# A change to a kernel

A Trainium2 kernel in Tile for eight cores. Each change is traced through the code before it is run; then its result is given, and at the end why.

## The inputs

From the reference program:

~~~python
kernel_name = 'mk_seq_preln_d1_jaxref_r4_bfd567'
~~~

The reference program's inputs, by name, type and shape, before any split over the cores:

~~~text
L0_attn_x: bfloat16 [2, 2048, 512]
L0_attn_CQ_w: bfloat16 [128, 512]
L0_attn_CQ_b: bfloat16 [128]
L0_attn_CQC_w: bfloat16 [0, 128]
L0_attn_CQC_b: bfloat16 [0]
L0_attn_CQR_w: bfloat16 [128, 512]
L0_attn_CQR_b: bfloat16 [128]
L0_attn_CKV_w: bfloat16 [128, 512]
L0_attn_CKV_b: bfloat16 [128]
L0_attn_CKR_w: bfloat16 [128, 512]
L0_attn_CKR_b: bfloat16 [128]
L0_attn_CKC_w: bfloat16 [0, 128]
L0_attn_CKC_b: bfloat16 [0]
L0_attn_CV_w: bfloat16 [128, 128]
L0_attn_CV_b: bfloat16 [128]
L0_attn_OUT_w: bfloat16 [512, 128]
L0_attn_OUT_b: bfloat16 [512]
L0_ffn_gate_w: bfloat16 [8, 512]
L0_ffn_w1: bfloat16 [8, 512, 352]
L0_ffn_w2: bfloat16 [8, 352, 512]
L0_ffn_w3: bfloat16 [8, 512, 352]
L0_ffn_sw1: bfloat16 [512, 352]
L0_ffn_sw2: bfloat16 [352, 512]
L0_ffn_sw3: bfloat16 [512, 352]
~~~

## The kernel

This version passes the check below.

~~~python
import numpy as np
from contextlib import ExitStack
import concourse.bass as bass
from concourse import mybir
from concourse.masks import make_identity
F = mybir.dt.float32
B = mybir.dt.bfloat16
E = mybir.EngineType
A = mybir.ActivationFunctionType
ALU = mybir.AluOpType
AX = mybir.AxisListType
GROUP = [list(range(8))]
H = 352
HP = 384
CAP = 64
I32 = mybir.dt.int32
SHIFT = 280.0
BOUND2 = 313600.0
NORM2 = 900.0
FORCE = 0
def input_shard_spec():
    return {"L0_attn_x": ("core_a", ("core_b", "hbm"), None)}
def rope_tables():
    inv = 1.0 / 10000.0 ** (np.arange(0, 128, 2, dtype=np.float32) / np.float32(128))
    ang = np.arange(2048, dtype=np.float32)[None, :] * inv.astype(np.float32)[:, None]
    ang = np.concatenate([ang, ang], 0).astype(np.float64)
    sign = np.where(np.arange(128) < 64, -1.0, 1.0)[:, None]
    return np.stack([np.cos(ang), np.sin(ang) * sign], 1).astype(np.float32)
def kernel(tc, ins, outs):
    nc = tc.nc
    g = {k.replace("L0_attn_", "").replace("L0_ffn_", ""): v for k, v in ins.items()}
    out = outs[0]
    tab = nc.inline_tensor(rope_tables().reshape(128, 4096), name="rope_tab")
    augr = np.zeros((2, 16, 4096), np.float32)
    augr[0, 0], augr[1, 0] = -SHIFT, 1.0
    aug = nc.inline_tensor(augr.reshape(32, 4096), name="aug_rows")
    pid = nc.gpsimd.partition_id()
    sh0 = (pid % 4) * 512
    SYNC = mybir.DependencyInfo(mybir.DependencyClass.Sync, mybir.DependencyReason.DATA)
    def after(later, earlier):
        tc.add_manual_dep(later.ins, earlier.ins.name, SYNC, reason="order")
    with ExitStack() as es:
        sb = es.enter_context(tc.sbuf_pool(name="sb", bufs=1))
        wk = es.enter_context(tc.sbuf_pool(name="wk", bufs=2))
        pS = es.enter_context(tc.psum_pool(name="pS", bufs=2))
        pA = es.enter_context(tc.psum_pool(name="pA", bufs=1))
        pH = es.enter_context(tc.psum_pool(name="pH", bufs=3))
        xs = sb.tile([128, 4, 512], B, name="xs")
        xv = g["x"][0].rearrange("(j p) d -> p j d", p=128)
        for j in (0, 2):
            nc.sync.dma_start(out=xs[:, j : j + 2, :], in_=xv[:, j : j + 2, :])
        wnat = sb.tile([128, 3, 512], B, name="wnat", tag="t_wnat")
        for i, n in enumerate(("CKR_w", "CQR_w", "CKV_w")):
            nc.sync.dma_start(out=wnat[:, i, :], in_=g[n][:, :])
        zer = sb.tile([128, 512], B, name="zer")
        nc.vector.memset(zer[:], 0.0)
        mhalf = sb.tile([128, 1], F, name="mhalf")
        nc.vector.memset(mhalf[:], -0.5)
        ones = sb.tile([1, 128], B, name="ones")
        nc.vector.memset(ones[:], 1.0)
        warm = sb.tile([128, 2], F, name="warm")
        nc.scalar.activation(warm[:, 0:1], mhalf[:], A.Gelu)
        ident = sb.tile([128, 128], B, name="ident")
        make_identity(nc, ident[:])
        cs = sb.tile([128, 2, 512], F, name="cs", tag="t_cs")
        nc.gpsimd.dma_start(out=cs[:], in_=tab[:, :].rearrange("p (t s) -> p t s", t=2)[:, :, bass.ds(sh0, 512)])
        rows = sb.tile([1, 1024], B, name="rows")
        for i, n in enumerate(("CKR_b", "CQR_b", "CKV_b", "CV_b")):
            nc.sync.dma_start(out=rows[:, 128 * i : 128 * i + 128], in_=g[n].rearrange("(o p) -> o p", o=1))
        cvn = sb.tile([128, 128], B, name="cvn")
        nc.sync.dma_start(out=cvn[:], in_=g["CV_w"][:, :])
        nc.sync.dma_start(out=rows[:, 512:1024], in_=g["OUT_b"].rearrange("(o p) -> o p", o=1))
        own = sb.tile([128, 4, 128], B, name="own")
        nc.sync.dma_start(out=own[:], in_=g["OUT_w"].rearrange("(k p) c -> p k c", p=128))
        gwn = sb.tile([8, 512], B, name="gwn")
        nc.sync.dma_start(out=gwn[:], in_=g["gate_w"][:, :])
        QT = sb.tile([64, 8, 512], B, name="QT")
        KT = sb.tile([64, 8, 512], B, name="KT")
        def norm(src, dst):
            st = wk.tile([128, 6], F, name="st")
            mv = wk.tile([128, 2], F, name="mv")
            rs = wk.tile([128, 1], F, name="rs")
            nc.vector.bn_stats(st[:], src)
            nc.vector.bn_aggr(mv[:], st[:])
            nc.vector.tensor_scalar(rs[:], mv[:, 1:2], 1e-5, None, op0=ALU.add)
            p = nc.gpsimd.tensor_tensor(rs[:], rs[:], mhalf[:], op=ALU.pow)
            nc.vector.tensor_scalar(dst, src, mv[:, 0:1], rs[:], op0=ALU.subtract, op1=ALU.mult)
            return p
        def tr(n):
            return pH.tile([128, n, 128], B, name="tr", tag="h")
        dummy = pA.tile([128, 512], F, name="dummy", tag="acc")
        def keep_busy(n, rhs):
            for _ in range(n):
                nc.tensor.matmul(dummy[:], zer[:, 0:128], rhs, start=True, stop=True)
        keep_busy(10, zer[:])
        wT = sb.tile([128, 5, 4, 128], B, name="wT", tag="t_wT")
        for i in range(3):
            t = tr(4)
            for k in range(4):
                nc.tensor.transpose(t[:, k], wnat[:, i, k * 128 : (k + 1) * 128], ident[:])
            nc.scalar.copy(wT[:, i], t[:])
            if i < 2:
                nc.scalar.copy(wT[:, 3 + i, :, 0:64], t[:, :, 64:128])
                nc.scalar.copy(wT[:, 3 + i, :, 64:128], t[:, :, 0:64])
            keep_busy(2, wnat[:, i])
        xnT = sb.tile([128, 4, 512], B, name="xnT", tag="t_xnT")
        for j in range(4):
            xn = wk.tile([128, 512], B, name="xn")
            lastpow = norm(xs[:, j, :], xn[:])
            t = tr(4)
            for k in range(4):
                nc.tensor.transpose(t[:, k], xn[:, k * 128 : (k + 1) * 128], ident[:])
            last = (nc.vector.tensor_copy if j % 2 else nc.scalar.copy)(xnT[:, :, j * 128 : (j + 1) * 128], t[:])
            keep_busy(3, xn[:])
        for t, r, v in ((KT, 16, 1), (QT, 16, 0), (KT, 48, 1), (QT, 48, 0)):
            m = 8 if r == 16 else 4
            after(nc.gpsimd.dma_start(out=t[r : r + 16, 0:m], in_=aug[16 * v : 16 * v + 16, 0 : 512 * m].rearrange("o (a f) -> o a f", f=512)), lastpow)
        bp = pH.tile([128, 5], F, name="bp", tag="h")
        for i in range(3):
            nc.tensor.matmul(bp[:, i : i + 1], rows[:, 128 * i : 128 * i + 128], ones[:, 0:1], start=True, stop=True)
        for i in range(2):
            nc.tensor.matmul(bp[0:64, 3 + i : 4 + i], rows[:, 128 * i + 64 : 128 * i + 128], ones[:, 0:1], start=True, stop=True)
            nc.tensor.matmul(bp[64:128, 3 + i : 4 + i], rows[:, 128 * i : 128 * i + 64], ones[:, 0:1], start=True, stop=True)
        bias = sb.tile([128, 5], F, name="bias")
        nc.scalar.copy(bias[:], bp[:])
        cvT = sb.tile([128, 128], B, name="cvT")
        t = tr(1)
        nc.tensor.transpose(t[:, 0], cvn[:], ident[:])
        nc.scalar.copy(cvT[:], t[:, 0])
        def proj(*idx):
            p = pS.tile([128, 2, 512], F, name="pp", tag="s")
            for q, i in enumerate(idx):
                for k in range(4):
                    nc.tensor.matmul(p[:, q], wT[:, i, k], xnT[:, k], start=k == 0, stop=k == 3)
            return p
        hm = sb.tile([128, 8], B, name="hm")
        nc.gpsimd.memset(hm[:], 1.0)
        nc.gpsimd.affine_select(out=hm[:], in_=hm[:], pattern=[[-16, 8]], compare_op=ALU.is_ge, fill=0.0, base=0, channel_multiplier=1)
        nc.gpsimd.affine_select(out=hm[:], in_=hm[:], pattern=[[16, 8]], compare_op=ALU.is_ge, fill=0.0, base=15, channel_multiplier=-1)
        qk = sb.tile([128, 2, 512], B, name="qk")
        gelus = []
        ckv = sb.tile([128, 512], B, name="ckv")
        for i in range(2):
            pp = proj(i, 3 + i)
            tt = wk.tile([128, 2, 512], F, name="tt", tag="big")
            nc.vector.scalar_tensor_tensor(tt[:, 0], pp[:, 0], bias[:, i : i + 1], cs[:, 0], op0=ALU.add, op1=ALU.mult)
            nc.vector.scalar_tensor_tensor(tt[:, 1], pp[:, 1], bias[:, 3 + i : 4 + i], cs[:, 1], op0=ALU.add, op1=ALU.mult)
            nc.vector.tensor_tensor(tt[:, 0], tt[:, 0], tt[:, 1], op=ALU.add)
            gelus.append(nc.scalar.activation(qk[:, i], tt[:, 0], A.Gelu))
        keep_busy(14, qk[:, 1])
        p = proj(2)
        gelus.append(nc.scalar.activation(ckv[:], p[:, 0], A.Gelu, bias=bias[:, 2:3]))
        vs = sb.tile([128, 8, 4, 32], B, name="vs")
        nc.gpsimd.memset(vs[:, :, :, 16:32], 0.0)
        nc.gpsimd.memset(vs[:, :, :, 16:17], 1.0)
        pv = pH.tile([128, 4, 128], F, name="pv", tag="h")
        for j in range(4):
            nc.tensor.matmul(pv[:, j], ones[:], rows[:, 384:512], start=True, stop=False)
            nc.tensor.matmul(pv[:, j], ckv[:, j * 128 : (j + 1) * 128], cvT[:], start=False, stop=True)
        nc.vector.tensor_copy(vs[:, :, :, 0:16], pv[:].rearrange("p j (s c) -> p s j c", c=16))
        sq = sb.tile([128, 2, 512], B, name="sq")
        nc.vector.tensor_tensor(sq[:], qk[:], qk[:], op=ALU.mult)
        nb = pH.tile([128, 2, 8, 4], F, name="nb", tag="h")
        for i in range(2):
            for j in range(4):
                nc.tensor.matmul(nb[:, i, :, j], sq[:, i, j * 128 : j * 128 + 128], hm[:], start=True, stop=True)
        nc.vector.tensor_reduce(vs[:, :, 0, 17:19].rearrange("p s i -> p i s"), nb[:], axis=AX.X, op=ALU.max)
        w = nc.scalar.activation(warm[:, 1:2], mhalf[:], A.Exp)
        for i in gelus:
            after(w, i)
        Va = sb.tile([128, 8, 4, 32], B, name="Va")
        with tc.collective(replica_groups=GROUP, shared_outs=[QT[0:16], KT[0:16], Va[:]], sems=3) as cc:
            i0 = cc.remote_dma_broadcast_einops(KT[0:16], qk[:, 0], remote_sem=cc.sems[0], rearrange="R (S p) f -> S p R f")
            i1 = cc.remote_dma_broadcast_einops(QT[0:16], qk[:, 1], remote_sem=cc.sems[1], rearrange="R (S p) f -> S p R f")
            i2 = cc.remote_dma_broadcast_einops(
                Va[:].rearrange("p r j c -> p r (j c)"), vs[:].rearrange("p s j c -> p s (j c)"),
                remote_sem=cc.sems[2], rearrange="R P S F -> S P R F")
            cc.wait_inc(cc.sems[0], i0, acquire=[KT[0:16]])
            cc.wait_inc(cc.sems[1], i1, acquire=[QT[0:16]])
            cc.wait_inc(cc.sems[2], i2, acquire=[Va[:]])
        nc.vector.tensor_copy(KT[32:48, 0:4], KT[0:16, 4:8])
        arrived = nc.vector.tensor_copy(QT[32:48, 0:4], QT[0:16, 4:8])
        w1 = sb.tile([128, 9, 4, HP], B, name="w1")
        w3 = sb.tile([128, 9, 4, HP], B, name="w3")
        w2 = sb.tile([128, 9, 3, 512], B, name="w2")
        for w in (w1, w3):
            nc.gpsimd.memset(w[:, :, :, H:HP], 0.0)
        def load_weights(dep, *experts):
          for e in experts:
            a = g["w1"][e] if e < 8 else g["sw1"]
            c = g["w3"][e] if e < 8 else g["sw3"]
            d = g["w2"][e] if e < 8 else g["sw2"]
            ds = [
                nc.sync.dma_start(out=w1[:, e, :, 0:H], in_=a.rearrange("(k p) h -> p k h", p=128)),
                nc.sync.dma_start(out=w3[:, e, :, 0:H], in_=c.rearrange("(k p) h -> p k h", p=128)),
                nc.sync.dma_start(out=w2[:, e, 0:2], in_=d[0:256].rearrange("(t p) d -> p t d", p=128)),
                nc.sync.dma_start(out=w2[0:96, e, 2], in_=d[256:352]),
            ]
            for i in ds:
                after(i, dep)
        load_weights(lastpow, 8, 0, 1)
        load_weights(arrived, 2, 3, 4)
        tri = sb.tile([128, 128], B, name="tri")
        nc.gpsimd.memset(tri[:], 1.0)
        nc.gpsimd.affine_select(out=tri[:], in_=tri[:], pattern=[[1, 128]], compare_op=ALU.is_gt, fill=0.0, base=0, channel_multiplier=-1)
        slot = sb.tile([128, 128], F, name="slot")
        nc.gpsimd.iota(slot[:], pattern=[[1, 128]], base=-128, channel_multiplier=0, allow_small_or_imprecise_dtypes=True)
        slotb = sb.tile([128, 128], B, name="slotb")
        nc.gpsimd.tensor_copy(slotb[:], slot[:])
        owT = sb.tile([128, 4, 128], B, name="owT")
        t = tr(4)
        for k in range(4):
            nc.tensor.transpose(t[:, k], own[:, k], ident[:])
        nc.vector.tensor_copy(owT[:], t[:])
        gT = sb.tile([128, 4, 8], B, name="gT")
        t = pH.tile([128, 4, 8], B, name="tg", tag="h")
        for k in range(4):
            nc.tensor.transpose(t[:, k], gwn[:, k * 128 : (k + 1) * 128], ident[0:8, 0:8])
        nc.vector.tensor_copy(gT[:], t[:])
        ob = sb.tile([128, 512], B, name="ob")
        t = pH.tile([128, 512], F, name="pob", tag="h")
        nc.tensor.matmul(t[:], ones[:], rows[:, 512:1024], start=True, stop=True)
        nc.vector.tensor_copy(ob[:], t[:])
        identf = sb.tile([128, 128], F, name="identf")
        nc.gpsimd.tensor_copy(identf[:], ident[:])
        Qv = QT[:].rearrange("p i (j t) -> p i j t", j=4)
        Kv = KT[:].rearrange("p r (j t) -> p r j t", j=4)
        ao = sb.tile([128, 4, 8, 16], B, name="ao")
        mx = sb.tile([128, 2], F, name="mx")
        nc.vector.tensor_reduce(mx[:], Va[:, :, 0, 17:19].rearrange("p r i -> p i r"), axis=AX.X, op=ALU.max)
        t = pH.tile([1, 2, 128], F, name="mt", tag="h")
        for i in range(2):
            nc.tensor.transpose(t[:, i], mx[:, i : i + 1], identf[:])
        fl = sb.tile([1, 8], F, name="fl")
        nc.vector.tensor_reduce(fl[:, 0:2], t[:], axis=AX.X, op=ALU.max)
        nc.vector.tensor_tensor(fl[:, 2:3], fl[:, 0:1], fl[:, 1:2], op=ALU.mult)
        nc.vector.tensor_scalar(fl[:, 3:4], fl[:, 2:3], BOUND2, None, op0=ALU.is_gt)
        nc.vector.tensor_scalar(fl[:, 4:6], fl[:, 0:2], NORM2, None, op0=ALU.is_gt)
        ints = sb.tile([1, 8], I32, name="ints")
        flg = sb.tile([128, 2], F, name="flg")
        allf = sb.tile([128, 8, 2], F, name="allf")
        nc.vector.memset(flg[:], 0.0)
        nc.vector.tensor_reduce(flg[0:1, 0:1], fl[:, 3:6], axis=AX.X, op=ALU.max)
        CORE = [E.PE, E.Activation, E.DVE, E.Pool]
        tail_mask = sb.tile([128, 128], F, name="tail_mask")
        nc.gpsimd.memset(tail_mask[:], 0.0)
        nc.gpsimd.affine_select(out=tail_mask[:], in_=tail_mask[:], pattern=[[-1, 128]], compare_op=ALU.is_ge, fill=-3e38, base=0, channel_multiplier=1)
        def true_max():
            m = wk.tile([128, 32, 32], B, name="rowmax", tag="big")
            nc.vector.memset(m[:], 0.0)
            keep = wk.tile([64, 1], F, name="keep")
            nc.vector.memset(keep[:], 0.0)
            nc.vector.tensor_scalar(keep[:], slot[0:64, 0:1], 0.0, None, op0=ALU.is_lt)
            nc.gpsimd.affine_select(out=keep[:], in_=keep[:], pattern=[[0, 1]], compare_op=ALU.not_equal, fill=0.0, base=-16, channel_multiplier=1)
            nc.gpsimd.affine_select(out=keep[:], in_=keep[:], pattern=[[0, 1]], compare_op=ALU.not_equal, fill=0.0, base=-48, channel_multiplier=1)
            for b in range(2):
                for qt in range(16):
                    c = 16 * b + qt
                    nk = (qt + 1) * 128
                    part = wk.tile([128, 6], F, name="part")
                    q = Qv[32 * b : 32 * b + 16, qt // 4, qt % 4, :]
                    for n, k0 in enumerate(range(0, nk, 512)):
                        w = min(512, nk - k0)
                        p = pS.tile([128, 2, 512], F, name="s", tag="s")
                        nc.tensor.matmul(p[:, 0, 0:w], q, KT[32 * b : 32 * b + 16, k0 // 512, 0:w], start=True, stop=True)
                        if k0 + w == nk:
                            d = wk.tile([128, 128], F, name="diag")
                            nc.vector.tensor_tensor(d[:], p[:, 0, w - 128 : w], tail_mask[:], op=ALU.add)
                            nc.vector.tensor_reduce(part[:, 5:6], d[:], axis=AX.X, op=ALU.max)
                            w -= 128
                        if w:
                            nc.vector.tensor_reduce(part[:, n : n + 1], p[:, 0, 0:w], axis=AX.X, op=ALU.max)
                        else:
                            nc.vector.tensor_copy(part[:, n : n + 1], part[:, 5:6])
                    nn = -(-nk // 512)
                    nc.vector.tensor_copy(part[:, nn : nn + 1], part[:, 5:6])
                    nc.vector.tensor_reduce(m[:, c, 16:17], part[:, 0 : nn + 1], axis=AX.X, op=ALU.max, negate=True)
            for i in range(4):
                t = pH.tile([64, 4, 128], B, name="mT", tag="h")
                for b in range(2):
                    for q in range(4):
                        nc.tensor.transpose(t[32 * b : 32 * b + 32, q], m[:, 16 * b + 4 * i + q], ident[:])
                nc.vector.scalar_tensor_tensor(
                    QT[:, i], QT[:, i], keep[:], t[:].rearrange("p q f -> p (q f)"), op0=ALU.mult, op1=ALU.add)
        oTs = [wk.tile([128, 2, 128], F, name="oT", bufs=4) for _ in range(4)]
        def attention(j):
            acc = pA.tile([128, 2, 128], F, name="acc", tag="acc")
            lo = lambda kt: max(0, -(-(kt - j) // 4))
            groups, kt = [], 0
            while kt < 13 + j:
                n = {4: 1, 3: 1, 2: 2, 1: 4}[4 - lo(kt)]
                groups.append(list(range(kt, min(kt + n, 13 + j))))
                kt += n
            pend = None
            def pv(kts, i0, pt):
                for q, kt in enumerate(kts):
                    for par in range(2):
                        acts = [i for i in range(i0, 4) if i % 2 == par]
                        if not acts:
                            continue
                        for b in range(2):
                            c = 32 * (2 * b + par)
                            nc.tensor.matmul(
                                acc[c : c + 32, acts[0] // 2 : 2], Va[:, 4 * b + kt // 4, kt % 4, :], pt[:, b, q, acts[0] - i0 :: 2],
                                start=kt == 0, stop=False, skip_group_check=True, tile_position=(0, c))
            for kts in groups:
                i0 = lo(kts[0])
                na = 4 - i0
                n = len(kts)
                st = pS.tile([128, 2, 512], F, name="s", tag="s")
                sv = st[:, :, 0 : n * na * 128].rearrange("p b (n f) -> p b n f", n=n)
                for q, kt in enumerate(kts):
                    for b in range(2):
                        nc.tensor.matmul(
                            sv[:, b, q], Kv[32 * b : 32 * b + 32, kt // 4, kt % 4, :], Qv[32 * b : 32 * b + 32, i0:4, j, :], start=True, stop=True)
                pt = wk.tile([128, 2, n, na, 128], B, name="pt", bufs=4)
                nc.scalar.activation(pt[:].rearrange("p b n a f -> p b (n a f)"), st[:, :, 0 : n * na * 128], A.Exp, scale=0.25)
                for q, kt in enumerate(kts):
                    if kt >= j and (kt - j) % 4 == 0:
                        nc.gpsimd.affine_select(
                            out=pt[:, :, q, 0], in_=pt[:, :, q, 0], pattern=[[0, 2], [1, 128]], compare_op=ALU.is_ge, fill=0.0, base=0, channel_multiplier=-1)
                if pend:
                    pv(*pend)
                pend = (kts, i0, pt)
                yield
            pv(*pend)
            oT = oTs[j]
            nc.vector.tensor_copy(oT[:], acc[:])
        def finish(j):
            oT = oTs[j]
            o = pH.tile([128, 2, 2, 2, 32], F, name="ot", tag="h")
            for i in range(2):
                nc.tensor.transpose(o[:, i].rearrange("p b r c -> p (b r c)"), oT[:, i], identf[:])
            rd = wk.tile([128, 2, 2, 2, 1], F, name="rd")
            nc.vector.reciprocal(rd[:], o[:, :, :, :, 16:17])
            for b in range(2):
                nc.vector.tensor_tensor(
                    ao[:, j, 4 * b : 4 * b + 4].rearrange("p (h r) c -> p h r c", h=2), o[:, :, b, :, 0:16],
                    rd[:, :, b].to_broadcast([128, 2, 2, 16]), op=ALU.mult)
        Ar = sb.tile([128, 4, 8, 16], B, name="Ar")
        x1 = sb.tile([128, 4, 512], F, name="x1")
        xh = sb.tile([128, 4, 512], B, name="xh", tag="t_cs")
        xhT = sb.tile([128, 4, 4, 128], B, name="xhT", tag="t_wT")
        sel = sb.tile([128, 4, 8, CAP], B, name="sel", tag="t_xnT")
        swT = sb.tile([128, 4, 4, 128], B, name="swT", tag="t_wnat")
        res = sb.tile([128, 4, 512], B, name="res")
        allr = sb.tile([128, 2, 8, 512], B, name="allr")
        sws = {}
        tps = sb.tile([128, 4, 8, 1], B, name="tps")
        cbs = sb.tile([128, 4, 8, 1], B, name="cbs")
        ov = sb.tile([128, 4, 8], F, name="ov")
        base = sb.tile([128, 5, 8], F, name="base")
        nc.gpsimd.memset(base[:, 0], 0.0)
        hot = sb.tile([128, 8], F, name="hot")
        hs_ = sb.tile([128, 4], F, name="hs_")
        names = sb.tile([1, 8], F, name="names")
        nc.gpsimd.iota(names[:], pattern=[[1, 8]], base=0, channel_multiplier=0, allow_small_or_imprecise_dtypes=True)
        onesq = sb.tile([128, 128], B, name="onesq")
        nc.gpsimd.memset(onesq[:], 1.0)
        def post(j, fresh=True):
            nc.gpsimd.tensor_tensor(x1[:, j], xs[:, j], ob[:], op=ALU.add)
            yield 0.6
            finish(j)
            yield 1.3
            with tc.collective(replica_groups=GROUP, shared_outs=[Ar[:, j]], sems=1) as cc:
                n = cc.remote_dma_broadcast_einops(Ar[:, j], ao[:, j], remote_sem=cc.sems[0], rearrange="R P S F -> S P R F")
                cc.wait_inc(cc.sems[0], n, acquire=[Ar[:, j]])
            yield 3.5
            t = tr(1)
            nc.tensor.transpose(t[:, 0], Ar[:, j].rearrange("p r c -> p (r c)"), ident[:])
            at = wk.tile([128, 128], B, name="at")
            i = nc.vector.tensor_copy(at[:], t[:, 0])
            if fresh:
                load_weights(i, *{0: (5, 6), 1: (7,)}.get(j, ()))
            yield 0.5
            o = pH.tile([128, 512], F, name="o", tag="h")
            nc.tensor.matmul(o[:], at[:], owT[:].rearrange("p k c -> p (k c)"), start=True, stop=True)
            nc.vector.tensor_add(x1[:, j], o[:], x1[:, j])
            norm(x1[:, j], xh[:, j])
            yield 4.2
            t = tr(4)
            for k in range(4):
                nc.tensor.transpose(t[:, k], xh[:, j, k * 128 : (k + 1) * 128], ident[:])
            nc.vector.tensor_copy(xhT[:, j], t[:])
            yield 0.6
            lg = pH.tile([128, 8], F, name="lg", tag="h")
            for k in range(4):
                nc.tensor.matmul(lg[:], xhT[:, j, k], gT[:, k], start=k == 0, stop=k == 3)
            l = wk.tile([128, 8], F, name="l")
            sg = wk.tile([128, 8], F, name="sg")
            m8 = wk.tile([128, 8], F, name="m8")
            ms = wk.tile([128, 8], B, name="ms")
            dn = wk.tile([128, 1], F, name="dn")
            cb = cbs[:, j]
            nc.vector.tensor_copy(l[:], lg[:])
            nc.scalar.activation(sg[:], lg[:], A.Tanh, scale=0.5)
            nc.vector.max(m8[:], l[:])
            nc.vector.tensor_scalar(ms[:], l[:], m8[:, 1:2], None, op0=ALU.is_ge)
            yield 1.2
            ps = pH.tile([128, 2, 8], F, name="ps", tag="h")
            nc.tensor.matmul(ps[:, 0], tri[:], ms[:], start=True, stop=True)
            nc.tensor.matmul(ps[:, 1], onesq[:], ms[:], start=True, stop=True)
            tp = tps[:, j]
            nc.vector.scalar_tensor_tensor(tp[:, :, 0], ms[:], -128.0, ps[:, 0], op0=ALU.mult, op1=ALU.add)
            nc.vector.tensor_tensor(
                sel[:, j], slotb[:, None, 0:CAP].to_broadcast([128, 8, CAP]), tp.to_broadcast([128, 8, CAP]), op=ALU.is_equal)
            nc.vector.tensor_scalar(ov[:, j], ps[:, 1], -float(CAP), 0.0, op0=ALU.add, op1=ALU.max)
            nc.vector.scalar_tensor_tensor(sg[:], sg[:], 1.0, ms[:], op0=ALU.add, op1=ALU.mult)
            nc.vector.tensor_reduce(dn[:], sg[:], axis=AX.X, op=ALU.add)
            nc.vector.tensor_scalar(dn[:], dn[:], 2e-20, 0.8, op0=ALU.add, op1=ALU.mult)
            nc.vector.reciprocal(dn[:], dn[:])
            nc.vector.tensor_scalar(cb[:, :, 0], sg[:], dn[:], None, op0=ALU.mult)
            sw = wk.tile([128, 8, CAP], B, name="sw")
            nc.gpsimd.tensor_tensor(sw[:], sel[:, j], cb.to_broadcast([128, 8, CAP]), op=ALU.mult)
            sws[j] = sw
            nc.gpsimd.tensor_tensor(base[:, j + 1], base[:, j], ov[:, j], op=ALU.add)
            yield 1.0
        ybank, added = {}, set()
        def routed(j, selv, swv, shared, spare=False):
            pool, tag = (pS, "s") if spare else (pH, "h")
            xc = allr[:, 0, 0:4].rearrange("p k (e s) -> p k e s", e=8) if spare else wk.tile([128, 4, 8, CAP], B, name="xc", tag="big")
            for k in range(4):
                p = pool.tile([128, 8, CAP], F, name="gp", tag=tag)
                nc.tensor.matmul(p[:].rearrange("p e s -> p (e s)"), xh[:, j, k * 128 : (k + 1) * 128], selv.rearrange("p e s -> p (e s)"), start=True, stop=True)
                if k % 2:
                    nc.scalar.copy(xc[:, k], p[:])
                else:
                    nc.vector.tensor_copy(xc[:, k], p[:])
                if k == 1:
                    yield
            yield
            yb = allr[:, 0, 4:8] if spare else wk.tile([128, 4, 512], B, name="yb", bufs=1)
            sT = allr[:, 1, 0].rearrange("p (c t) -> p c t", c=4) if spare else swT[:, j]
            def down(c, gs):
                ys = pool.tile([128, 512], F, name="ys", tag=tag)
                for ht in range(3):
                    sz = 96 if ht == 2 else 128
                    for q in range(2):
                        nc.tensor.matmul(ys[64 * q : 64 * q + 64], gs[q][0:sz, ht], w2[0:sz, 2 * c + q, ht], start=ht == 0, stop=ht == 2)
                nc.scalar.copy(yb[:, c], ys[:])
            prev = None
            for c in range(4):
                gs = []
                for e in (2 * c, 2 * c + 1):
                    hu = pool.tile([128, 2, 3, CAP], F, name="hs", tag=tag)
                    for v, w in enumerate((w1, w3)):
                        for ht in range(3):
                            for k in range(4):
                                nc.tensor.matmul(hu[:, v, ht], w[:, e, k, ht * 128 : ht * 128 + 128], xc[:, k, e], start=k == 0, stop=k == 3)
                    th = allr[:, 1, 1, 0 : 3 * CAP].rearrange("p (t s) -> p t s", t=3) if spare else wk.tile([128, 3, CAP], B, name="ths")
                    gg = allr[:, 1, 2 + e % 4, 0 : 3 * CAP].rearrange("p (t s) -> p t s", t=3) if spare else wk.tile([128, 3, CAP], B, name="gs", bufs=4)
                    nc.scalar.activation(th[:], hu[:, 0], A.Tanh, scale=0.5)
                    nc.vector.scalar_tensor_tensor(gg[:], th[:], 1.0, hu[:, 0], op0=ALU.add, op1=ALU.mult)
                    nc.vector.tensor_tensor(gg[:], gg[:], hu[:, 1], op=ALU.mult)
                    gs.append(gg)
                    yield
                if c == 1:
                    t = pool.tile([128, 4, 128], B, name="tr", tag=tag)
                    for k in range(4):
                        nc.tensor.transpose(t[:, k], swv()[:, 2 * k : 2 * k + 2].rearrange("p e s -> p (e s)"), ident[:])
                    nc.vector.tensor_copy(sT, t[:])
                if prev:
                    down(*prev)
                prev = (c, gs)
                yield
            down(*prev)
            yield
            y = pool.tile([128, 512], F, name="y", tag=tag)
            for n, (gg, q, ht) in enumerate(shared):
                sz = 96 if ht == 2 else 128
                nc.tensor.matmul(y[:], gg[0:sz, q], w2[0:sz, 8, ht], start=n == 0, stop=False)
            for c in range(4):
                nc.tensor.matmul(y[:], sT[:, c], yb[:, c], start=c == 0 and not shared, stop=c == 3)
            ybank[j] = y
        def moe(j, redo=False):
            shared = []
            for hts in ((0, 1), (2,)):
                m = len(hts)
                hu = pH.tile([128, 2, 2, 128], F, name="hu", tag="h")
                for q, ht in enumerate(hts):
                    for v, w in enumerate((w1, w3)):
                        for k in range(4):
                            nc.tensor.matmul(hu[:, v, q], w[:, 8, k, ht * 128 : ht * 128 + 128], xhT[:, j, k], start=k == 0, stop=k == 3)
                th = wk.tile([128, 2, 128], B, name="th")
                gg = wk.tile([128, 2, 128], B, name="gg", bufs=4)
                nc.scalar.activation(th[:, 0:m], hu[:, 0, 0:m], A.Tanh, scale=0.5)
                nc.vector.scalar_tensor_tensor(gg[:, 0:m], th[:, 0:m], 1.0, hu[:, 0, 0:m], op0=ALU.add, op1=ALU.mult)
                nc.vector.scalar_tensor_tensor(gg[:, 0:m], gg[:, 0:m], 0.5, hu[:, 1, 0:m], op0=ALU.mult, op1=ALU.mult)
                for q, ht in enumerate(hts):
                    shared.append((gg, q, ht))
                yield
            yield from routed(j, sel[:, j], lambda: sws[j], shared)
            nc.vector.tensor_add((res if j in added and not redo else x1)[:, j], ybank[j][:], x1[:, j])
        def add(j, y):
            nc.vector.tensor_add((res if j in ready else x1)[:, j], y, x1[:, j])
            added.add(j)
        def spill():
            u = wk.tile([128, 2, 4, 8], F, name="u8")
            v = wk.tile([128, 2, 4, 1], F, name="v8")
            nc.vector.tensor_reduce(hs_[:, 0:1], base[:, 4], axis=AX.X, op=ALU.max)
            nc.vector.tensor_reduce(hs_[:, 1:2], base[:, 4], axis=AX.X, op=ALU.add)
            yield
            nc.vector.tensor_scalar(hot[:], base[:, 4], hs_[:, 0:1], None, op0=ALU.is_ge)
            nc.vector.tensor_scalar(hs_[:, 2:3], hs_[:, 1:2], hs_[:, 0:1], None, op0=ALU.is_gt)
            nc.vector.scalar_tensor_tensor(u[:, 0], tps[:, :, :, 0], -float(CAP), base[:, 0:4], op0=ALU.is_ge, op1=ALU.mult)
            yield
            nc.vector.scalar_tensor_tensor(flg[:, 1:2], hs_[:, 0:1], float(CAP), hs_[:, 2:3], op0=ALU.is_gt, op1=ALU.max)
            yield
            nc.vector.scalar_tensor_tensor(hs_[:, 3:4], hs_[:, 0:1], 0.0, flg[:, 1:2], op0=ALU.is_gt, op1=ALU.is_gt)
            nc.gpsimd.tensor_tensor(hot[:], hot[:], hs_[:, 3:4].to_broadcast([128, 8]), op=ALU.mult)
            hb = hot[:, None, :].to_broadcast([128, 4, 8])
            nc.gpsimd.tensor_tensor(fl[:, 0:8], hot[0:1], names[:], op=ALU.mult)
            nc.gpsimd.tensor_tensor(u[:, 0], u[:, 0], tps[:, :, :, 0], op=ALU.add)
            nc.gpsimd.tensor_tensor(u[:, 0], u[:, 0], hb, op=ALU.mult)
            nc.gpsimd.tensor_tensor(u[:, 1], cbs[:, :, :, 0], hb, op=ALU.mult)
            yield
            yield
            nc.vector.tensor_reduce(hs_[0:1, 3:4], fl[:, 0:8], axis=AX.X, op=ALU.add)
            nc.vector.tensor_reduce(v[:, :, :, 0], u[:], axis=AX.X, op=ALU.add)
            nc.vector.tensor_copy(ints[:, 2:3], hs_[0:1, 3:4])
            s2 = wk.tile([128, 2, 4, CAP], B, name="s2", tag="pt", bufs=4)
            nc.vector.tensor_tensor(
                s2[:, 0], slotb[:, None, 128 - CAP : 128].to_broadcast([128, 4, CAP]), v[:, 0].to_broadcast([128, 4, CAP]), op=ALU.is_equal)
            nc.gpsimd.tensor_tensor(s2[:, 1], s2[:, 0], v[:, 1].to_broadcast([128, 4, CAP]), op=ALU.mult)
            with tc.collective(replica_groups=GROUP, shared_outs=[allf[:]], sems=1) as cc:
                n = cc.remote_dma_broadcast_einops(allf[:], flg[:], remote_sem=cc.sems[0], repeat="R p f -> S p R f")
                cc.wait_inc(cc.sems[0], n, acquire=[allf[:]])
            yield
            yield
            e = nc.values_load(ints[0:1, 2:3], engines=[E.PE], min_val=0, max_val=7)
            gp = pS.tile([128, 4, CAP], F, name="gp2", tag="s")
            for k in range(4):
                for j in range(4):
                    nc.tensor.matmul(gp[:, k], xh[:, j, k * 128 : (k + 1) * 128], s2[:, 0, j], start=j == 0, stop=j == 3)
            x2 = wk.tile([128, 4, CAP], B, name="x2", tag="pt", bufs=4)
            nc.vector.tensor_copy(x2[:], gp[:])
            yield
            t2 = pS.tile([CAP, 4, 128], B, name="t2", tag="s")
            for j in range(4):
                nc.tensor.transpose(t2[:, j], s2[:, 1, j], ident[:])
            sT = wk.tile([CAP, 4, 128], B, name="sT", tag="pt", bufs=4)
            nc.scalar.copy(sT[:], t2[:])
            yield
            hu = pS.tile([128, 2, 512], F, name="hu2", tag="s")
            g2 = wk.tile([CAP, 2, 512], B, name="g2", tag="pt", bufs=4)
            for q, w in enumerate((w1, w3)):
                for k in range(4):
                    nc.tensor.matmul(hu[0:CAP, q, 0:H], x2[:, k], w[:, bass.ds(e, 1), k, 0:H].rearrange("p o h -> p (o h)"), start=k == 0, stop=k == 3)
                if not q:
                    nc.scalar.activation(g2[:, 1, 0:H], hu[0:CAP, 0, 0:H], A.Tanh, scale=0.5)
                    nc.vector.scalar_tensor_tensor(g2[:, 0, 0:H], g2[:, 1, 0:H], 1.0, hu[0:CAP, 0, 0:H], op0=ALU.add, op1=ALU.mult)
                yield
            nc.vector.tensor_tensor(g2[:, 0, 0:H], g2[:, 0, 0:H], hu[0:CAP, 1, 0:H], op=ALU.mult)
            yield
            t3 = pS.tile([128, 3, CAP], B, name="t3", tag="s")
            for ht in range(3):
                sz = 96 if ht == 2 else 128
                nc.tensor.transpose(t3[0:sz, ht], g2[:, 0, ht * 128 : ht * 128 + sz], ident[0:CAP, 0:CAP])
            gT2 = wk.tile([128, 3, CAP], B, name="gT2", tag="pt", bufs=4)
            nc.scalar.copy(gT2[:, 0:2], t3[:, 0:2])
            nc.scalar.copy(gT2[0:96, 2], t3[0:96, 2])
            yield
            y2 = pS.tile([128, 512], F, name="y2", tag="s")
            for ht in range(3):
                sz = 96 if ht == 2 else 128
                nc.tensor.matmul(y2[0:CAP], gT2[0:sz, ht], w2[0:sz, bass.ds(e, 1), ht].rearrange("p o d -> p (o d)"), start=ht == 0, stop=ht == 2)
            yb = wk.tile([CAP, 512], B, name="yb2", tag="pt", bufs=4)
            nc.scalar.copy(yb[:], y2[0:CAP])
            yield
            for j in range(4):
                o = pS.tile([128, 512], F, name="y3", tag="s")
                nc.tensor.matmul(o[:], sT[:, j], yb[:], start=True, stop=True)
                add(j, o[:])
                yield
        def send(j, store):
            with tc.collective(replica_groups=GROUP, shared_outs=[allr[:, j % 2]], sems=1) as cc:
                n = cc.remote_dma_broadcast_einops(allr[:, j % 2], res[:, j], remote_sem=cc.sems[0], repeat="R p f -> S p R f")
                cc.wait_inc(cc.sems[0], n, acquire=[allr[:, j % 2]])
            store.dma_start(
                out=out.rearrange("b (i j p) d -> j p (b i) d", j=4, p=128)[j], in_=allr[:, j % 2])
        def chain():
            for j in range(4):
                for _ in attention(j):
                    yield None
                yield j
        with tc.manual_schedule(engines={E.PE, E.Activation, E.DVE, E.Pool, E.SP}):
            att, posts, moes, ready = chain(), [], [], []
            posted = sent = tick = 0
            spilled, spills = False, None
            now = 0.0
            while sent < 4:
                tick += 1
                if att is not None:
                    j = next(att, -1)
                    if j == -1:
                        att = None
                    elif j is not None:
                        posts.append([now, j, post(j)])
                    else:
                        now += 0.3 if moes else 0.95
                for p in posts:
                    if p[0] <= now:
                        w = next(p[2], None)
                        if w is None:
                            p[0] = 1e9
                            moes.append((p[1], moe(p[1])))
                            posted += 1
                            if posted == 4:
                                spills = spill()
                        else:
                            p[0] = now + w
                for _ in range(1 + tick % 2 if att is not None else 1):
                    if moes:
                        now += 1.1
                        if next(moes[0][1], -1) == -1:
                            ready.append(moes.pop(0)[0])
                    elif att is None:
                        now += 0.5
                if spills and next(spills, -1) == -1:
                    spills, spilled = None, True
                if ready and spilled:
                    send(ready.pop(0), nc.sync)
                    sent += 1
            nc.vector.tensor_reduce(hs_[0:1, 3:4], allf[0:1].rearrange("p r f -> p (r f)"), axis=AX.X, op=ALU.max)
            nc.vector.tensor_copy(ints[:, 0:1], hs_[0:1, 3:4])
            rare = nc.values_load(ints[0:1, 0:1], engines=CORE + [E.SP], min_val=0, max_val=1)
            with tc.If(rare > (0 if not FORCE else -1)):
                true_max()
                for j in range(4):
                    for _ in attention(j):
                        pass
                    for _ in post(j, False):
                        pass
                    for _ in moe(j, True):
                        pass
                    s2 = wk.tile([128, 8, CAP], B, name="sel2", tag="pt", bufs=4)
                    sw2 = wk.tile([128, 8, CAP], B, name="sw2", tag="pt", bufs=4)
                    nc.vector.tensor_tensor(
                        s2[:], slotb[:, None, CAP : 2 * CAP].to_broadcast([128, 8, CAP]), tps[:, j].to_broadcast([128, 8, CAP]), op=ALU.is_equal)
                    nc.vector.tensor_tensor(sw2[:], s2[:], cbs[:, j].to_broadcast([128, 8, CAP]), op=ALU.mult)
                    for _ in routed(j, s2[:], lambda: sw2, [], True):
                        pass
                    nc.vector.tensor_add(res[:, j], ybank[j][:], x1[:, j])
                    send(j, nc.scalar)
~~~

## The check

Each version is built for the chip and then run in the instruction-level simulator with its race detector on. The run must end, and the outputs must be finite and agree with the reference within bounds. A version can fail by a data race, a semaphore race, a deadlock, NaN or inf, wrong values, a read of memory that it has not written, or a refusal by the build. The simulator fills memory that was never written with NaN and refuses most reads of bytes that still belong to an earlier tile. Tile gives a tile its slot at its first write; tiles of one tag take their slots in the order in which the code first writes them, while other ready work may be reordered; a deadlock over slots is found when the kernel is built.

## Change 1, to the kernel above

~~~diff
--- before.py
+++ after.py
@@ -82,8 +82,7 @@
             rs = wk.tile([128, 1], F, name="rs")
             nc.vector.bn_stats(st[:], src)
             nc.vector.bn_aggr(mv[:], st[:])
-            nc.vector.tensor_scalar(rs[:], mv[:, 1:2], 1e-5, None, op0=ALU.add)
-            p = nc.gpsimd.tensor_tensor(rs[:], rs[:], mhalf[:], op=ALU.pow)
+            p = nc.gpsimd.tensor_scalar(rs[:], mv[:, 1:2], 1e-5, -0.5, op0=ALU.add, op1=ALU.pow)
             nc.vector.tensor_scalar(dst, src, mv[:, 0:1], rs[:], op0=ALU.subtract, op1=ALU.mult)
             return p
         def tr(n):
@@ -283,6 +282,8 @@
                 nc.vector.scalar_tensor_tensor(
                     QT[:, i], QT[:, i], keep[:], t[:].rearrange("p q f -> p (q f)"), op0=ALU.mult, op1=ALU.add)
         oTs = [wk.tile([128, 2, 128], F, name="oT", bufs=4) for _ in range(4)]
+        moes = []
+        fill = lambda: not moes
         def attention(j):
             acc = pA.tile([128, 2, 128], F, name="acc", tag="acc")
             lo = lambda kt: max(0, -(-(kt - j) // 4))
@@ -345,6 +346,10 @@
         swT = sb.tile([128, 4, 4, 128], B, name="swT", tag="t_wnat")
         res = sb.tile([128, 4, 512], B, name="res")
         allr = sb.tile([128, 2, 8, 512], B, name="allr")
+        def base_rows():
+            for j in range(4):
+                nc.vector.tensor_tensor(x1[:, j], xs[:, j], ob[:], op=ALU.add)
+        base_rows()
         sws = {}
         tps = sb.tile([128, 4, 8, 1], B, name="tps")
         cbs = sb.tile([128, 4, 8, 1], B, name="cbs")
@@ -358,7 +363,6 @@
         onesq = sb.tile([128, 128], B, name="onesq")
         nc.gpsimd.memset(onesq[:], 1.0)
         def post(j, fresh=True):
-            nc.gpsimd.tensor_tensor(x1[:, j], xs[:, j], ob[:], op=ALU.add)
             yield 0.6
             finish(j)
             yield 1.3
@@ -584,7 +588,7 @@
                     yield None
                 yield j
         with tc.manual_schedule(engines={E.PE, E.Activation, E.DVE, E.Pool, E.SP}):
-            att, posts, moes, ready = chain(), [], [], []
+            att, posts, ready = chain(), [], []
             posted = sent = tick = 0
             spilled, spills = False, None
             now = 0.0
@@ -603,7 +607,7 @@
                         w = next(p[2], None)
                         if w is None:
                             p[0] = 1e9
-                            moes.append((p[1], moe(p[1])))
+                            moes.append([p[1], moe(p[1]), 0])
                             posted += 1
                             if posted == 4:
                                 spills = spill()
@@ -612,6 +616,10 @@
                 for _ in range(1 + tick % 2 if att is not None else 1):
                     if moes:
                         now += 1.1
+                        if len(moes) > 1 and moes[0][2] >= 12 and moes[1][2] < 4:
+                            next(moes[1][1])
+                            moes[1][2] += 1
+                        moes[0][2] += 1
                         if next(moes[0][1], -1) == -1:
                             ready.append(moes.pop(0)[0])
                     elif att is None:
@@ -626,6 +634,7 @@
             rare = nc.values_load(ints[0:1, 0:1], engines=CORE + [E.SP], min_val=0, max_val=1)
             with tc.If(rare > (0 if not FORCE else -1)):
                 true_max()
+                base_rows()
                 for j in range(4):
                     for _ in attention(j):
                         pass
~~~

### Trace

1. The hunks in order.
   - `norm`: the DVE add and the Pool `tensor_tensor` pow become one Pool `tensor_scalar` from `mv[:, 1:2]` to `rs` (wk, [128,1] F).
   - `moes = []` and an unused `fill` are created earlier.
   - `base_rows()` is added. It writes `x1[:, j]` for all four j on DVE and is called before the schedule and again inside the `tc.If`.
   - `post` loses its Pool write of `x1[:, j]`.
   - `moes` is no longer rebound in the schedule.
   - Its entries become `[j, generator, count]`.
   - The second MoE generator is advanced up to four steps while the first has count 12 or more. This touches tags "h" (pH, 3), "big" (wk, 2), `th` (2) and `gg` (4).

2. Is the new Pool instruction legal and equal? `nc.gpsimd.tensor_scalar(rs[:], mv[:, 1:2], 1e-5, -0.5, op0=ALU.add, op1=ALU.pow)` has one SBUF input, one SBUF output and two immediates. No PSUM operand appears, even for `norm(x1[:, j], xh[:, j])`. It computes (var + 1e-5)^-0.5, the former value. `pow` already ran on Pool in the old line; the Trainium skill does not list which Pool forms accept it, so a little doubt stays.

3. Who writes the bytes that it reads? `nc.vector.bn_aggr(mv[:], st[:])` fills `mv` first, and the later DVE line reads `mv[:, 0:1]` and `rs[:]`. These are tracked cross-engine edges. `rs` now has Pool as its first writer, and its old slot's reader is a DVE instruction two norms back, already emitted. `return p` still gives an instruction, so `lastpow` keeps its `.ins`. `mhalf` still feeds `warm`.

4. Does every `x1[:, j]` have its base before `nc.vector.tensor_add(x1[:, j], o[:], x1[:, j])`? The first `base_rows()` stands after `x1`, `xs` and `ob` are created; `ob` was filled by `nc.vector.tensor_copy(ob[:], t[:])` and `xs` by DMA. `x1` has its own tag in `sb`, so its earlier first write displaces nothing. The DVE operands are [128,512] in SBUF, both starting at partition 0, so the cross-quadrant hazard the Trainium skill's Vector engine page describes does not arise.

5. Is the rare path rebased? By then `x1` holds sums from `post`, `spill` and perhaps `moe`. `base_rows()` after `true_max()` overwrites all four rows before the loop. Inside, `post(j, False)`, `moe(j, True)` (redo writes `x1`) and the last add touch row j only, so rebasing all four at once gives what four rebasings gave. `xs` and `ob` have unshared tags and still hold their data. `post` now opens with `yield 0.6`, an empty first step, harmless.

6. Python names: `moes` is a list in the kernel scope, and the loop only calls methods on it. `ready.append(moes.pop(0)[0])` still takes j, and `add` tests `j in ready` against ints. `fill` is never called.

7. How many steps has a `moe`? Two shared yields, two in the gather of `routed` (after k=1 and after k=3), three per c for 12, and one after the last `down`: 17 yields, with the 18th `next` ending it. Four early steps cover both shared halves and the whole `xc` gather, so `next(moes[1][1])` cannot raise StopIteration. `yb` (bufs=1) is called only in step 5, so it is not touched early.

8. The schedule by hand. Attention has 8, 9, 10 and 11 groups for j=0..3. Post 0 begins at tick 9 (now 7.6), and MoE 0 enters at tick 28. MoE 1 enters at tick 33. MoE 0 reaches count 10 at tick 34 and 12 at tick 35. MoE 1's early steps fall at ticks 36, 37, 37 and 38, beside MoE 0's steps 13 to 16. MoE 0 ends at tick 39; MoE 1 resumes with count 4 at step 5. MoE 2 enters at tick 41, takes early steps at ticks 47 to 50, and MoE 1 ends at tick 52. MoE 3 enters at tick 58, when MoE 2 makes step 10; its early steps are ticks 61 to 64.

9. Does `gg` overflow four slots? MoE 0 holds two until its `y` at tick 39, and MoE 1 takes the other two at ticks 36 and 37. MoE 2's two are first written at ticks 47 and 48, after MoE 0's readers were emitted. MoE 3's come at ticks 61 and 62, after MoE 1's `y` at tick 52. Four slots are exactly enough.

10. "big": `xc` of MoE 0 is read until its c=3 (steps 14 and 15), and MoE 1's `xc` at tick 37 uses the other slot. MoE 2's `xc` at tick 49 takes the slot that MoE 0 left; MoE 3's at ticks 63 and 64 takes MoE 1's. No third one is live. The `tt` tiles and `rowmax` lie outside these ticks.

11. `sw` has two slots and is read at c==1, step 10. Row 2 is first written at tick 40, after row 0's read at tick 34. Row 3 is written at tick 57, after row 1's read at tick 44. The early steps only bring these reads forward, so no Pool write waits for a PE read queued behind it.

12. "h" has three banks. Could an interleave strand one? Each "h" tile in `post`, `moe` and `routed` is filled and its readers are emitted inside one step; `y` is allocated after yield 17 and consumed by the final `tensor_add` in the same `next`. No bank is held across a yield, so every wait points to instructions emitted earlier. No cycle forms.

13. Data for the early steps: a `moe` is appended only when its `post` has ended, after `xhT[:, j]`, `xh[:, j]` and `sel[:, j]` were written. `th` is consumed in its step. `gs` and `swT` are reached only by the front generator.

14. Does `spill` still pair with `moe`? It begins at tick 58 and has 18 yields; its adds fall at ticks 72 to 75. MoE 2 ends at tick 66, so rows 0 to 2 are in `ready` and the adds go to `res`. MoE 3 ends about tick 80; row 3's add goes to `x1`, and the later `tensor_add` finds 3 in `added` and writes `res`. Sends wait for `spilled`, so no row leaves early or twice.

15. Weighing: no fault was found. The riskiest new access is MoE j+1's early write of `gg` and `xc` while MoE j still reads its own; `moes[1][2] < 4` with `bufs=4` and the two "big" slots closes it. Small doubt remains over the Pool `tensor_scalar` pow form. The forecast is that the version passes.

Verdict before the run: it passes the check (chance of passing: 90 in 100).

### Result

The version was refused by the build.

~~~text
AssertionError: tensor_scalar on nc.gpsimd: op0=add and op1=pow must each be one of bypass, add, subtract, mult, max, min, is_equal, is_gt, is_ge, is_le, is_lt, the Pool engine's TENSOR_SCALAR op set (neuron-cc: NCC_IXCG966 "Instruction engine check failed (Pool)"; a bit-vector op pair is a Vector-engine-only form there, NCC_IBIR766). not_equal and the bit-vector ops run on nc.vector.tensor_scalar; divide, pow, mod and abs_max on neither engine's tensor_scalar
~~~

## Trying a fix

The build refuses a Pool `tensor_scalar` with op0=add and op1=pow: add is in the Pool set it prints, pow is not, and pow is on neither engine's `tensor_scalar`. The changed line in `norm` asks for exactly that pair. The kernel before the change raised to the power with a Pool `tensor_tensor` against `mhalf`, a different form, which passed. So folding the power into the immediate -0.5 set the fault off. A repair must take pow out of `tensor_scalar`, still give (var + 1e-5)^-0.5 in `rs`, and still return an instruction for `lastpow`. Moving the line to DVE would be refused too. Keeping the add on Pool and following it with the former `tensor_tensor` preserves the intended all-Pool computation. `norm` is the only place with this slip.

~~~diff
--- before.py
+++ after.py
@@ -83,5 +83,6 @@
             nc.vector.bn_stats(st[:], src)
             nc.vector.bn_aggr(mv[:], st[:])
-            p = nc.gpsimd.tensor_scalar(rs[:], mv[:, 1:2], 1e-5, -0.5, op0=ALU.add, op1=ALU.pow)
+            nc.gpsimd.tensor_scalar(rs[:], mv[:, 1:2], 1e-5, None, op0=ALU.add)
+            p = nc.gpsimd.tensor_tensor(rs[:], rs[:], mhalf[:], op=ALU.pow)
             nc.vector.tensor_scalar(dst, src, mv[:, 0:1], rs[:], op0=ALU.subtract, op1=ALU.mult)
             return p
~~~

The add is in the printed Pool set, and the `tensor_tensor` pow is the form that passed before. Both Pool instructions cover the same 128 partitions with one column, so each core reads what it wrote itself, and Tile tracks the dependency on `rs`. No tile or slot is added. What remains is the single-op form with `None` on Pool, and the interleaved MoE steps and `base_rows()`, which the refused build never exercised; their slot counts appear to fit. Chance of passing: 90 in 100.

The patched version passed the check.

The run confirms that a Pool add with one op, followed by the Pool `tensor_tensor` pow, passes the check together with `base_rows()` and the early MoE steps; the patched version was not run on a chip. The patch cures the fault for the check. It gives up only the folding of add and pow into one instruction, and keeps the move of the add to Pool. No other printed line uses pow in a `tensor_scalar`.

## Why change 1 failed

The deciding rule is that an ALU op is admitted per engine and per instruction form. It comes from the build's message. Before the change, `norm` kept to it by raising to the power in a `tensor_tensor`, with the exponent read from the tile `mhalf`. The refusal looks at the instruction's own ops, so no schedule or slot count bears on it.

On a chip. The build refuses this version, so no program exists and nothing reaches a chip.

The trace in hindsight. Step 2 went wrong. It checked operands, memory and value, then argued that "`pow` already ran on Pool in the old line". That line was a `tensor_tensor`, so it showed nothing about `tensor_scalar`. The step felt "a little doubt", yet the forecast stayed at 90. The printed code gave a warning: the passing kernel spends a DVE instruction, a separate Pool instruction and a constant tile on what one `tensor_scalar` with two immediates would express, and it uses `pow` in no `tensor_scalar`.

Steps 7 and 12 hold: 17 yields in a `moe`, and no "h" bank held across a yield. The patched version keeps `base_rows()` and the early MoE steps unchanged, and its run showed no second fault.

To carry over. When a change moves an ALU op to another instruction form or to another engine, check that the op belongs to that form's set on that engine. The same op working in `tensor_tensor` on Pool says nothing about `tensor_scalar`.
